# A change to a kernel

A Trainium2 kernel in raw Bass. Each change is traced through the code before it is run; then its result is given, and at the end why.

## The inputs

The reference program's inputs, by name, type and shape:

~~~text
x: float32 [64, 128, 256]
ctx_1024: float32 [64, 128, 256]
g_xattn: float32 [2]
g_ffn: float32 [2]
L0_ffn_w1: float32 [1024, 256]
L0_ffn_conv_w: float32 [1024, 1, 3]
L0_ffn_conv_b: float32 [1024]
L0_ffn_w2: float32 [256, 1024]
L1_xattn_Wq: float32 [256, 256]
L1_xattn_Wk: float32 [256, 256]
L1_xattn_Wv: float32 [256, 256]
L1_ffn_gate_weight: float32 [8, 256]
L1_ffn_e_score_correction_bias: float32 [8]
L1_ffn_gate_proj: float32 [8, 128, 256]
L1_ffn_up_proj: float32 [8, 128, 256]
L1_ffn_down_proj: float32 [8, 256, 128]
~~~

## The kernel

This version passes the check below. Parts that the changes do not touch are left out, as marked.

~~~python
from contextlib import ExitStack
import concourse.bass as bass
from concourse import mybir
F32 = mybir.dt.float32
F16 = mybir.dt.float16
ALU = mybir.AluOpType
ACT = mybir.ActivationFunctionType
AX = mybir.AxisListType
P = 128
TILES = 64
D = 256
DC = D // P
# ... lines 13 to 18 stand in the diff
UNROLL = 8
HID = 1024
HC = HID // P
GT = 4
GROUPS = TILES // GT
GW = GT * P
EXPERTS = 8
EGROUPS = 4
TOP = 2
WS = 32.0
# ... lines 29 to 31 left out
def reach(engine, semaphore, value):
    if isinstance(value, int) and value <= 0:
        return
    engine.wait_ge(semaphore, value)
# ... lines 36 to 45 left out
def inside(t, count):
    return not isinstance(t, int) or 0 <= t < count
class Shared:
    pass
def load_stage(nc, io, m, sem):
# ... lines 51 to 59 left out
    with nc.Block() as block:
        @block.sync
        def _(sp):
            for c in range(chunks):
                sp.dma_start(m.x[:, c * per:(c + 1) * per, :], x_view[:, c * per:(c + 1) * per, :]).then_inc(x_in[c], 16)
            for c in range(chunks):
                sp.dma_start(m.ctx[:, c * per:(c + 1) * per, :], ctx_view[:, c * per:(c + 1) * per, :]).then_inc(ctx_in[c], 16)
            sp.wait_ge(ctx_in[0], 16)
        @block.scalar
        def _(act):
            act.dma_start(m.gates[:, 0:2], io["g_xattn"].rearrange("(a n) -> a n", a=1).broadcast_to([P, 2])).then_inc(gates_in, 16)
            act.dma_start(m.gates[:, 2:4], io["g_ffn"].rearrange("(a n) -> a n", a=1).broadcast_to([P, 2])).then_inc(gates_in, 16)
            act.wait_ge(gates_in, 32)
            nc.scalar.activation(m.tanh_gates[:, :], m.gates[:, :], ACT.Tanh).then_inc(tanh_made, 1)
            act.wait_ge(tanh_made, 1)
        @block.gpsimd
        def _(pool):
            nc.gpsimd.memset(m.ident32[:, :], 1.0).then_inc(const_made, 1)
            pool.wait_ge(const_made, 1)
            nc.gpsimd.affine_select(out=m.ident32[:, :], in_=m.ident32[:, :], pattern=[[-1, P]], compare_op=ALU.is_equal,
                                    fill=0.0, base=0, channel_multiplier=1).then_inc(const_made, 1)
            pool.wait_ge(const_made, 2)
            nc.gpsimd.tensor_copy(m.ident16[:, :], m.ident32[:, :]).then_inc(const_made, 1)
            nc.gpsimd.memset(m.ones32[:, :], 1.0).then_inc(const_made, 1)
            pool.wait_ge(const_made, 4)
        @block.vector
        def _(dve):
            for c in range(chunks):
                dve.wait_ge(x_in[c], 16)
                with dve.Fori(c * per // UNROLL, (c + 1) * per // UNROLL) as j:
                    for u in range(UNROLL):
                        nc.vector.bn_stats(m.stats[:, j * UNROLL + u, :], m.x[:, j * UNROLL + u, :])
def deviation_stage(nc, m, sem, name, start_loads=None):
# ... lines 93 to 96 left out
    with nc.Block() as block:
        if start_loads is not None:
            @block.sync
            def _(sp):
                start_loads(sp)
        @block.vector
        def _(dve):
            even_mean, even_dev, odd_mean, odd_dev = (m.stats[:, :, k] for k in (1, 2, 4, 5))
            nc.vector.tensor_tensor(m.mean2[:, :], even_mean, odd_mean, ALU.add).then_inc(joined, 1)
            nc.vector.tensor_tensor(m.root[:, :], even_mean, odd_mean, ALU.subtract).then_inc(joined, 1)
            nc.vector.tensor_tensor(m.rstd2[:, :], even_dev, odd_dev, ALU.add).then_inc(joined, 1)
            dve.wait_ge(joined, 3)
            nc.vector.tensor_scalar(m.mean2[:, :], m.mean2[:, :], 0.5, None, ALU.mult).then_inc(joined, 1)
            nc.vector.scalar_tensor_tensor(out=m.root[:, :], in0=m.root[:, :], scalar=D / 4.0, in1=m.root[:, :],
                                           op0=ALU.mult, op1=ALU.mult).then_inc(joined, 1)
            dve.wait_ge(joined, 5)
            nc.vector.tensor_tensor(m.rstd2[:, :], m.rstd2[:, :], m.root[:, :], ALU.add).then_inc(joined, 1)
            dve.wait_ge(joined, 6)
            nc.vector.tensor_scalar(m.rstd2[:, :], m.rstd2[:, :], 1.0 / D, LN_EPS, ALU.mult, ALU.add).then_inc(biased, 1)
            dve.wait_ge(rooted, 1)
            nc.vector.reciprocal(m.rstd2[:, :], m.root[:, :]).then_inc(inverted, 1)
            dve.wait_ge(inverted, 1)
        @block.scalar
        def _(act):
            act.wait_ge(biased, 1)
            nc.scalar.activation(m.root[:, :], m.rstd2[:, :], ACT.Sqrt).then_inc(rooted, 1)
def projection_weights(nc, io, m, w_hi, w_lo, psum, make_spread, sem):
    with ExitStack() as ctx:
# ... lines 125 to 128 left out
        def start_loads(sp):
            for n, name in enumerate(("L1_xattn_Wq", "L1_xattn_Wk", "L1_xattn_Wv")):
                sp.dma_start(raw[:, n, :, :], io[name].rearrange("(c p) d -> p c d", p=P)).then_inc(loaded, 16)
        deviation_stage(nc, m, sem, "deviation", start_loads)
        block = ctx.enter_context(nc.Block())
        @block.vector
        def _(dve):
            dve.wait_ge(loaded, 48)
            dve.wait_ge(hi_ok, 1)
            nc.vector.scalar_tensor_tensor(out=lo[:], in0=raw[:], scalar=WS, in1=hi[:], op0=ALU.mult, op1=ALU.subtract).then_inc(lo_ok, 1)
            for n in range(4):
                dve.wait_ge(turned, n + 1)
                dst = (w_hi, w_lo)[n // 2][:, n % 2, :]
                nc.vector.tensor_copy(dst, psum[n % 2][:, 0:6 * P]).then_inc(copied, 1)
            dve.wait_ge(copied, 4)
        @block.scalar
        def _(act):
            act.wait_ge(loaded, 48)
            nc.scalar.activation(hi[:], raw[:], ACT.Copy, scale=WS).then_inc(hi_ok, 1)
        @block.gpsimd
        def _(pool):
            make_spread(pool)
        @block.tensor
        def _(pe):
            for n in range(4):
                pe.wait_ge((hi_ok, lo_ok)[n // 2], 1)
                reach(pe, copied, n - 1)
                src = (hi, lo)[n // 2]
                for k in range(6):
                    last = nc.tensor.transpose(psum[n % 2][:, k * P:(k + 1) * P],
                                               src[:, k // 2, k % 2, (n % 2) * P:(n % 2 + 1) * P], m.ident16[:, :])
                last.then_inc(turned, 1)
def attention_stage(nc, io, m, layer, sem_scope):
# ... lines 162 to 172 stand in the diff
            return ctx.enter_context(nc.psum_tensor(f"a{layer}_{name}", [P, 2048 // (4 if dt == F32 else 2)], dt))
        turn = [bank("turn0", F16), bank("turn1", F16)]
        spread = sb("spread", [P, PAIRS, P], F16)
        spread_made = sem("spread_made")
        def make_spread(pool):
            nc.gpsimd.memset(spread[:], scale * scale).then_inc(spread_made, 1)
            pool.wait_ge(spread_made, 1)
            nc.gpsimd.affine_select(out=spread[:], in_=spread[:], pattern=[[-1, PAIRS], [0, P]],
                                    compare_op=ALU.is_equal, fill=0.0, base=0, channel_multiplier=1).then_inc(spread_made, 1)
            pool.wait_ge(spread_made, 2)
            nc.gpsimd.affine_select(out=spread[:], in_=spread[:], pattern=[[-1, PAIRS], [0, P]],
                                    compare_op=ALU.not_equal, fill=scale * scale, base=-SLOT, channel_multiplier=1).then_inc(spread_made, 1)
            pool.wait_ge(spread_made, 3)
        if layer:
            w_hi, w_lo = sb("w_hi", [P, DC, 3 * D], F16), sb("w_lo", [P, DC, 3 * D], F16)
            projection_weights(nc, io, m, w_hi, w_lo, turn, make_spread, sem)
        else:
            deviation_stage(nc, m, sem, "deviation")
        score = [bank(f"score{n}") for n in range(1 if layer else 2)]
# ... lines 192 to 241 stand in the diff
                    make_spread(pool)
        with nc.Block() as block:
            if layer:
                @block.sync
                def _(sp):
                    sp.wait_ge(cl_ok, 3 * EXPERTS)
# ... lines 248 to 253 stand in the diff
                    reach(pe, neg_ok, t + 1)
                    nc.tensor.transpose(score[-1][:, :].bitcast(F16)[:, 0:P], neg_max[:, u % 2, :, :].rearrange("p r n -> p (r n)"),
                                        m.ident16[:, :]).then_inc(m_turn, 1)
                def do_scores(t, u, g, after_turn):
                    if g == 0:
                        reach(pe, q_copied, t + 1)
                        reach(pe, k_copied, t + 1)
                    reach(pe, max_ok, t * NG + (g + 1 - len(score)))
                    if g == len(score) - 1 and after_turn:
# ... lines 263 to 269 left out
                def do_scores_t(t, u, g):
                    if g == 0:
                        reach(pe, m_copied, t + 1)
                    reach(pe, exp_ok, t * NG + (g - 1))
                    for k in range(HG):
                        h, half = head_of(g, k)
                        r = SLOT * half
                        dst = score_t[g % 2][:, k * P:(k + 1) * P]
                        nc.tensor.matmul(dst, k_turned[r:r + SLOT, u % 4, h // 2, :], q_turned[r:r + SLOT, u % 4, h // 2, :],
                                         start=True, stop=False)
# ... lines 280 to 302 stand in the diff
                                                   m.ident16[:, :])
                    last.then_inc(signal, 1)
                def turn_q(i, t, u):
                    reach(pe, ql_ok, t + 1)
                    if layer and inside(i - 1, TILES):
                        reach(pe, s_copied, i)
                    else:
                        reach(pe, q_copied, t)
                    turn_stack(turn[0], q_stack[:, u % 2, :, :, :], q_turn)
                def turn_k(t, u):
                    reach(pe, kl_ok, t + 1)
                    reach(pe, k_copied, t)
                    turn_stack(turn[1], k_stack[:, u % KR, :, :, :], k_turn)
                if layer:
                    parts = ((0, w_hi), (0, w_lo), (2, w_hi))
                    def project(dst, first, cols, u, source, signal):
                        for n, (part, w) in enumerate(parts):
                            for c in range(DC):
# ... lines 321 to 329 stand in the diff
                    uT, uS, uE, uV = ((u - lag) % UNROLL for lag in (TL, SL, EL, VL))
                    if run_exps:
                        turn_maxima(i - EL, uE)
                    if run_project:
                        reach(pe, s_copied, i)
# ... lines 335 to 348 stand in the diff
                            reach(pe, cl_ok, i + 1)
                            if run_turn:
                                reach(pe, q_copied, i - (TL - 1))
                            else:
                                reach(pe, s_copied, i)
                            for n in range(4 * DC):
                                last = nc.tensor.transpose(turn[0][:, n * P:(n + 1) * P],
                                                           split[:, u % 2, n // DC, (n % DC) * P:(n % DC + 1) * P], m.ident16[:, :])
                            last.then_inc(s_turn, 1)
                        if run_values and g == 3:
                            for values_g in range(NG):
                                do_values(i - VL, uV, values_g)
                        if run_exps:
                            do_scores_t(i - EL, uE, g)
                        if g == (1 if layer else 2) and run_turn:
                            turn_k(i - TL, uT)
                run_steps(pe, step, UNROLL, head, TILES, last_lag)
            @block.vector
            def _(dve):
                def take_max(t, g):
                    reach(dve, scores_ok, t * NG + (g + 1))
                    nc.vector.tensor_reduce(maxes[:, g * HG:(g + 1) * HG],
# ... lines 371 to 399 stand in the diff
                    if layer and inside(i - 2, TILES):
# ... lines 401 to 428 stand in the diff
                        take_max(i - SL, 3)
                        reach(dve, max_ok, (i - SL) * NG + NG)
                        nc.vector.tensor_scalar(neg_max[:, uS % 2, :, 0:PAIRS].rearrange("p r (a k) -> p r a k", k=HG),
                                                maxes[:, :].rearrange("p (a r k) -> p r a k", r=2, k=HG), -1.0 / (scale * scale), None,
                                                ALU.mult).then_inc(neg_ok, 1)
# ... lines 434 to 447 stand in the diff
                nc.scalar.preload_act_table(ACT.Exp)
                def do_exp(t, u, g):
# ... lines 450 to 459 stand in the diff
                    if not layer and isinstance(i, int) and i == head - 1:
                        for loaded in m.ctx_in[1:]:
                            act.wait_ge(loaded, 16)
                    if inside(i, TILES):
                        if layer:
# ... lines 465 to 472 stand in the diff
                        nc.scalar.activation(q_stack[:, (u - 1) % 2, :, 0:2, :], twice(q_ps[:, 0:D]), ACT.Relu).then_inc(qh_ok, 1)
                    if run_exps:
                        do_exp(i - EL, uE, 0)
# ... lines 476 to 485 stand in the diff
                        reach(act, k_turn, i - (TL - 1))
                        nc.scalar.activation(k_turned[:, (u - TL) % 4, :, :], turn[1][:, :].rearrange("p (n k) -> p n k", k=P), ACT.Copy).then_inc(k_copied, 1)
                    if run_exps:
# ... lines 489 to 504 stand in the diff
                            nc.gpsimd.tensor_tensor(split[:, u % 2, 3, :], m.ctx[:, i, :], split[:, u % 2, 1, :],
# ... lines 506 to 519 stand in the diff
    with ExitStack() as ctx:
        def sem(name):
            return ctx.enter_context(nc.semaphore(f"b_{name}"))
        def sb(name, shape, dt=F32):
            return ctx.enter_context(nc.sbuf_tensor(f"b_{name}", shape, dt))
        def bank(name, dt=F32):
            return ctx.enter_context(nc.psum_tensor(f"b_{name}", [P, 2048 // (4 if dt == F32 else 2)], dt))
        turn = [bank("turn0", F16), bank("turn1", F16)]
        hid = [bank("hid0"), bank("hid1")]
        out = [bank("out0"), bank("out1")]
# ... lines 530 to 537 left out
        with ExitStack() as prep:
# ... lines 539 to 545 left out
            def start_loads(sp):
                sp.dma_start(raw[0][:].rearrange("p (c d) -> p c d", c=HC), io["L0_ffn_w1"].rearrange("(c p) d -> p c d", p=P)).then_inc(w1_in, 16)
                sp.dma_start(raw[1][:].rearrange("p (c d) -> p c d", c=DC), io["L0_ffn_w2"].rearrange("(c p) d -> p c d", p=P)).then_inc(w_in, 16)
                with nc.allow_non_contiguous_dma(reason="small"):
                    sp.dma_start(taps[:], io["L0_ffn_conv_w"].rearrange("(c p) a k -> p c (a k)", p=P)).then_inc(taps_in, 16)
                    sp.dma_start(conv_b[:], io["L0_ffn_conv_b"].rearrange("(c p) -> p c", p=P)).then_inc(taps_in, 16)
# ... lines 552 to 554 left out
            def _(pe):
                pe.wait_ge(rows_ok, 2)
                nc.tensor.matmul(peaks[:, 0:2], m.ones32[:, :], rows[:, :], start=True, stop=True).then_inc(total_ok, 1)
                pe.wait_ge(chain, 13)
                for n in range(4):
                    reach(pe, copied, n - 1)
                    for k in range(8):
                        q = (n % 2) * 8 + k
                        a, b = (q % HC, q // HC) if n < 2 else (q % DC, q // DC)
                        width = D if n < 2 else HID
                        last = nc.tensor.transpose(turn[n % 2][:, k * P:(k + 1) * P],
                                                   tern[n // 2][:, a * width + b * P:a * width + (b + 1) * P], m.ident16[:, :])
                    last.then_inc(turned, 1)
            @block.vector
            def _(dve):
# ... lines 570 to 575 left out
                nc.vector.tensor_reduce(rows[:, 0:1], raw[0][:], AX.X, ALU.add, apply_absolute_value=True).then_inc(rows_ok, 1)
                dve.wait_ge(w_in, 16)
                nc.vector.tensor_reduce(rows[:, 1:2], raw[1][:], AX.X, ALU.add, apply_absolute_value=True).then_inc(rows_ok, 1)
# ... lines 579 to 591 left out
                for n in range(4):
                    dve.wait_ge(turned, n + 1)
                    dst = w1t[:, n % 2, :] if n < 2 else w2t[:, 4 * (n % 2):4 * (n % 2) + 4, :].rearrange("p c d -> p (c d)")
                    nc.vector.tensor_copy(dst, turn[n % 2][:, :]).then_inc(copied, 1)
                dve.wait_ge(copied, 4)
        normed = sb("normed", [P, GT, D])
# ... lines 598 to 611 left out
        (norm_ok, in_ok, deq_ok, hi_ok, lo_ok, t_turn, t_copied, hid_ok, tap_r, tap_l, conv_ok, hidden_ok,
         peak_ok, peak_turn, mid_ok, diag_ok, spread_ok, mult_ok, ints_ok, out_ok, fin_ok) = (sem(n) for n in (
             "norm_ok", "in_ok", "deq_ok", "hi_ok", "lo_ok", "t_turn", "t_copied", "hid_ok", "tap_r", "tap_l", "conv_ok",
             "hidden_ok", "peak_ok", "peak_turn", "mid_ok", "diag_ok", "spread_ok", "mult_ok", "ints_ok", "out_ok", "fin_ok"))
        with nc.Block() as block:
            @block.tensor
            def _(pe):
# ... lines 619 to 628 left out
                def second_product(t, half):
# ... lines 630 to 637 left out
                    if half == 1:
                        last.then_inc(out_ok, 1)
# ... lines 640 to 668 left out
            def _(dve):
                def convolve(t, u, c):
                    reach(dve, tap_l, t * HC + (c + 1))
                    dst = hidden[:, u % 2, c, :].rearrange("p (t k) -> p t k", k=P)[:, :, 0:P - 1]
                    nc.vector.scalar_tensor_tensor(out=dst, in0=hid[c % 2][:, :].rearrange("p (t k) -> p t k", k=P)[:, :, 1:P],
                                                   scalar=taps[:, c, 2:3], in1=dst, op0=ALU.mult, op1=ALU.add).then_inc(tap_r, 1)
                def largest(t, u, half):
                    last = half == 1
                    reach(dve, hidden_ok, t * HC + (HC if last else HC // 2))
                    dst = peak_half if last else peak_t
                    src = hidden[:, u % 2, half * HC // 2:(half + 1) * HC // 2, :].rearrange("p c k -> p k c")
                    nc.vector.tensor_reduce(dst[:, :], src, AX.X, ALU.max, apply_absolute_value=True).then_inc(peak_ok, 1)
# ... lines 681 to 683 left out
                def rescale(t, u, c):
                    if c == POOL_CHUNKS:
                        reach(dve, scales_ok, t + 1)
                    nc.vector.tensor_tensor(hidden[:, u % 2, c, :], hidden[:, u % 2, c, :], scales[:, :], ALU.mult).then_inc(mult_ok, 1)
                def round_hidden(t, u, n):
# ... lines 689 to 695 left out
                    nc.vector.tensor_scalar(ints[:, c, :], hidden[:, u % 2, c, :], MAGIC, MAGIC, ALU.add, ALU.subtract).then_inc(ints_ok, 1)
                def token_scales(t, u):
# ... lines 698 to 702 left out
                    nc.vector.reciprocal(scale_mid[:], peak_mid[:]).then_inc(mid_ok, 1)
# ... lines 704 to 738 left out
                def step(j, u):
                    for c in range(HC + 2):
                        if c < HC and inside(j - 1, GROUPS):
                            convolve(j - 1, u - 1, c)
                        if c == 1 and inside(j - 3, GROUPS):
                            t = j - 3
                            reach(dve, out_ok, t + 1)
                            for k in range(GT):
                                x = m.x[:, t * GT + k, :]
                                last = nc.vector.scalar_tensor_tensor(out=x, in0=out[k // 2][:, (k % 2) * D:(k % 2 + 1) * D],
# ... lines 749 to 771 left out
            def _(act):
                nc.scalar.preload_act_table(ACT.Silu)
                def split(j):
# ... lines 775 to 805 left out
            def _(pool):
                def step(j, u):
                    for c in range(HC):
                        if inside(j - 1, GROUPS):
# ... lines 810 to 812 left out
                            dst = hidden[:, (u - 1) % 2, c, :].rearrange("p (t k) -> p t k", k=P)[:, :, 1:P]
# ... lines 814 to 833 left out
def expert_stage(nc, io, m):
    lag, head = 2, 2
    with ExitStack() as ctx:
        def sem(name):
            return ctx.enter_context(nc.semaphore(f"e_{name}"))
        def sb(name, shape, dt=F32):
            return ctx.enter_context(nc.sbuf_tensor(f"e_{name}", shape, dt))
        def bank(name, dt=F32):
            return ctx.enter_context(nc.psum_tensor(f"e_{name}", [P, 2048 // (4 if dt == F32 else 2)], dt))
# ... lines 843 to 845 left out
        wt = {name: sb(f"{name}_t", [P, 2, DC, EXPERTS * P], F16) for name in ("gate", "up")}
# ... lines 847 to 853 left out
        with ExitStack() as prep:
# ... lines 855 to 866 left out
            def _(pool):
# ... lines 868 to 882 left out
            def _(act):
                for n in range(4):
                    if n < 3:
                        act.wait_ge(loaded[n], 16 if n < 2 else 32)
                        nc.scalar.activation(hi[n][:], raw[n], ACT.Copy, scale=WS).then_inc(hi_made, 1)
                    for c in range(DC if n else 0):
                        act.wait_ge(hi_turned, 2 * (n - 1) + c + 1)
                        dst, blocks = turned_to(n - 1, 0, c)
                        nc.scalar.activation(dst, blocks(turn[c][:, :]), ACT.Copy).then_inc(hi_copied, 1)
                act.wait_ge(hi_copied, 6)
            @block.vector
            def _(dve):
                for n in range(4):
# ... lines 896 to 900 left out
                    for c in range(DC if n else 0):
                        dve.wait_ge(lo_turned, 2 * (n - 1) + c + 1)
                        dst, blocks = turned_to(n - 1, 1, c)
# ... lines 904 to 913 left out
            def _(pe):
                for n in range(3):
                    for part, (made, turned, copied, dst, src) in enumerate((
                            (hi_made, hi_turned, hi_copied, turn, hi), (lo_made, lo_turned, lo_copied, turn_lo, lo))):
                        pe.wait_ge(made, n + 1)
                        for c in range(DC):
                            reach(pe, copied, 2 * n + c - 1)
                            for e in range(EXPERTS):
                                last = nc.tensor.transpose(dst[c][:, e * P:(e + 1) * P], src[n][:, e, c * P:(c + 1) * P], m.ident16[:, :])
                            last.then_inc(turned, 1)
        normed = sb("normed", [P, GT, D])
# ... lines 925 to 945 left out
        with nc.Block() as block:
            @block.sync
            def _(sp):
                view = io["out"].rearrange("b s d -> s b d")
                def step(j, u):
                    if inside(j - 2, GROUPS):
                        t = j - 2
                        reach(sp, fin_ok, t + 1)
                        sp.dma_start(view[:, (t * GT):(t * GT) + GT, :] if isinstance(t, int) else view[:, bass.ds(t * GT, GT), :],
                                     m.x[:, (t * GT):(t * GT) + GT, :] if isinstance(t, int) else m.x[:, bass.ds(t * GT, GT), :]).then_inc(stored, 16)
                run_steps(sp, step, 2, head, GROUPS, lag)
                sp.wait_ge(stored, 16 * GROUPS)
            @block.tensor
            def _(pe):
# ... lines 960 to 967 left out
                def down(t, e):
# ... lines 969 to 972 left out
                    for k in range(GT):
                        dst = out[k // 2][:, (k % 2) * D:(k % 2 + 1) * D]
# ... lines 975 to 1031 left out
            def _(dve):
# ... lines 1033 to 1084 left out
                def step(j, u):
# ... lines 1086 to 1091 left out
                    for e in range(EXPERTS):
                        if inside(j - 1, GROUPS):
                            expert(j - 1, u - 1, e)
                        if e == 0 and inside(j - 2, GROUPS):
                            t = j - 2
                            reach(dve, down_ok, t * EXPERTS + EXPERTS)
                            for k in range(GT):
                                x = m.x[:, t * GT + k, :]
                                last = nc.vector.scalar_tensor_tensor(out=x, in0=out[k // 2][:, (k % 2) * D:(k % 2 + 1) * D],
# ... lines 1101 to 1114 left out
            def _(act):
# ... lines 1116 to 1137 left out
            def _(pool):
                def step(j, u):
                    if inside(j, GROUPS):
                        reach(pool, hi_ok, j + 1)
                        nc.gpsimd.tensor_tensor(n_parts[:, 1, :, :], normed[:], n_parts[:, 0, :, :], ALU.subtract).then_inc(lo_ok, 1)
                    for e in range(EXPERTS):
                        if inside(j - 1, GROUPS):
                            reach(pool, ahi_ok, (j - 1) * EXPERTS + (e + 1))
                            nc.gpsimd.tensor_tensor(a_parts[:, e % 2, 1, :], act3[:, e % 2, :], a_parts[:, e % 2, 0, :],
                                                    ALU.subtract).then_inc(alo_ok, 1)
                run_steps(pool, step, 2, head, GROUPS, lag)
def build_program(nc, io):
    with ExitStack() as ctx:
        m = Shared()
        def sb(name, shape, dt=F32):
            return ctx.enter_context(nc.sbuf_tensor(name, shape, dt))
        def sem(name):
            return ctx.enter_context(nc.semaphore(name))
        m.x = sb("x", [P, TILES, D])
        m.gates, m.tanh_gates = sb("gates", [P, 4]), sb("tanh_gates", [P, 4])
        m.ident32, m.ident16 = sb("ident32", [P, P]), sb("ident16", [P, P], F16)
        m.ones32 = sb("ones32", [P, P])
        m.stats = sb("stats", [P, TILES, 6])
        m.mean2 = sb("mean", [P, TILES])
        m.root = sb("root", [P, TILES])
        m.rstd2 = sb("rstd", [P, TILES])
        m.rstd, m.mean = m.rstd2[:, :], m.mean2[:, :]
        m.router_raw, m.router_bias = sb("router_raw", [P, DC, EXPERTS]), sb("router_bias", [P, EXPERTS])
        m.ctx = sb("ctx", [P, TILES, D])
# ... lines 1167 to 1170 left out
        m.rstd, m.mean = (v[:, :].rearrange("p (j k) -> p j k", k=GT) for v in (m.rstd2, m.mean2))
        bitnet_stage(nc, io, m)
        m.rstd, m.mean = m.rstd2[:, :], m.mean2[:, :]
        attention_stage(nc, io, m, 1, sem)
        deviation_stage(nc, m, sem, "dev3")
        m.rstd, m.mean = (v[:, :].rearrange("p (j k) -> p j k", k=GT) for v in (m.rstd2, m.mean2))
# ... lines 1177 to 1195 left out
~~~

## The check

Each version is built for the chip and then run in the instruction-level simulator with its race detector on. The run must end, and the outputs must be finite and agree with the reference within bounds. A version can fail by a data race, a semaphore race, a deadlock, NaN or inf, wrong values, a read of memory that it has not written, or a refusal by the build. The simulator fills memory that was never written with NaN and refuses most reads of bytes that still belong to an earlier tile.

## Change 1, to the kernel above

~~~diff
--- before.py
+++ after.py
@@ -13,6 +13,7 @@
 HEADS = 16
 DH = D // HEADS
 SLOT = 4 * DH
+VW = 2 * DH
 HG = 4
 NG = HEADS // HG
 PAIRS = HEADS // 2
@@ -162,11 +163,14 @@
     L = layer
     scale = WS if layer else 1.0
     TL, SL, EL, VL = (n + L for n in (1, 2, 3, 4))
-    last_lag = 1 + VL
+    FL, last_lag = VL + 1, VL + 2
     head = UNROLL * (-(-last_lag // UNROLL))
     with ExitStack() as ctx:
+        held = []
+        ctx.callback(lambda: nc.clear_and_free_semaphores(held))
         def sem(name):
-            return ctx.enter_context(nc.semaphore(f"a{layer}_{name}"))
+            held.append(nc.alloc_semaphore(f"a{layer}_{name}"))
+            return held[-1]
         def sb(name, shape, dt):
             return ctx.enter_context(nc.sbuf_tensor(f"a{layer}_{name}", shape, dt))
         def bank(name, dt=F32):
@@ -192,50 +196,49 @@
         score_t = [bank("score_t0"), bank("score_t1")]
         out = bank("out")
         if layer:
-            q_ps, kv_ps = bank("q_ps"), bank("kv_ps")
+            q_ps, kv_ps, out_t = bank("q_ps"), bank("kv_ps"), out
         else:
-            unread = bank("unread")
-        KR, NR = (2, 1) if layer else (UNROLL, 2)
+            out_t = bank("out_t")
+        KR, VR = 2, (4 if layer else UNROLL)
         q_stack = sb("q_stack", [P, 2, HEADS, 4, DH], F16)
         k_stack = sb("k_stack", [P, KR, HEADS, 4, DH], F16)
         q_turned = sb("q_turned", [P, 4, HEADS // 2, P], F16)
         k_turned = sb("k_turned", [P, 4, HEADS // 2, P], F16)
-        normed = sb("normed", [P, NR, D], F32)
-        exp32 = sb("exp32", [P, NG, HG * P], F32)
-        exp_hi = sb("exp_hi", [P, 2, NG, HG, P], F16)
-        exp_lo = sb("exp_lo", [P, 2, NG, HG, P], F16)
+        normed = sb("normed", [P, 2, D], F32)
+        v_pad = sb("v_pad", [P, VR, HEADS, VW], F32)
+        exp32 = sb("exp32", [P, 2, NG, HG * P], F32)
+        out_t_sb = sb("out_t_sb", [P, NG, P], F32)
         maxes = sb("maxes", [P, HEADS], F32)
         neg_max = sb("neg_max", [P, 2, 2, SLOT], F16)
         neg_max_t = sb("neg_max_t", [P, 2, P], F16)
         rsum = sb("rsum", [P, HEADS], F32)
-        mixed = sb("mixed", [P, HEADS, DH], F32)
+        mixed = sb("mixed", [P, 2, D], F32)
         gate = sb("gate", [P, 1], F32)
         if layer:
             split = sb("split", [P, 2, 4, D], F16)
             split_t = sb("split_t", [P, 2, 4 * DC, P], F16)
-            v_hi = sb("v_hi", [P, UNROLL, HEADS, DH + 1], F16)
-            v_lo = sb("v_lo", [P, UNROLL, HEADS, DH], F16)
         made, nf_ok, qh_ok, ql_ok, kh_ok, kl_ok = (sem(n) for n in ("made", "nf_ok", "qh_ok", "ql_ok", "kh_ok", "kl_ok"))
         q_turn, k_turn, m_turn = sem("q_turn"), sem("k_turn"), sem("m_turn")
         q_copied, k_copied, m_copied = sem("q_copied"), sem("k_copied"), sem("m_copied")
         scores_ok, max_ok, neg_ok = sem("scores_ok"), sem("max_ok"), sem("neg_ok")
-        scores_t_ok, exp_ok, exp_lo_ok = sem("scores_t_ok"), sem("exp_ok"), sem("exp_lo_ok")
-        values_ok, out_read, fin_ok = sem("values_ok"), sem("out_read"), sem("fin_ok")
+        scores_t_ok, exp_ok, v_ok = sem("scores_t_ok"), sem("exp_ok"), sem("v_ok")
+        values_ok, evicted, out_ok, rsum_ok, out_read, fin_ok = (sem(n) for n in (
+            "values_ok", "evicted", "out_ok", "rsum_ok", "out_read", "fin_ok"))
         if layer:
             nh_ok, nl_ok, ch_ok, cl_ok = sem("nh_ok"), sem("nl_ok"), sem("ch_ok"), sem("cl_ok")
-            s_turn, s_copied, q_proj, kv_proj, vl_ok = sem("s_turn"), sem("s_copied"), sem("q_proj"), sem("kv_proj"), sem("vl_ok")
+            s_turn, s_copied, q_proj, kv_proj = sem("s_turn"), sem("s_copied"), sem("q_proj"), sem("kv_proj")
         with nc.Block() as block:
             @block.vector
             def _(dve):
                 nc.vector.memset(q_stack[:, :, :, 3, :], 0.0).then_inc(made, 1)
                 nc.vector.memset(neg_max[:], 0.0).then_inc(made, 1)
                 nc.vector.memset(k_stack[:, :, :, 3, :], 0.0).then_inc(made, 1)
-                dve.wait_ge(made, 3)
+                nc.vector.memset(v_pad[:], 0.0).then_inc(made, 1)
+                dve.wait_ge(made, 4)
                 nc.vector.memset(k_stack[:, :, :, 3, 0:1], 1.0).then_inc(made, 1)
+                nc.vector.memset(v_pad[:, :, :, DH:DH + 1], 1.0).then_inc(made, 1)
                 nc.vector.tensor_scalar(gate[:], m.tanh_gates[:, layer:layer + 1], 1.0 / scale, None, ALU.mult).then_inc(made, 1)
-                if layer:
-                    nc.vector.memset(v_hi[:, :, :, DH:DH + 1], 1.0).then_inc(made, 1)
-                dve.wait_ge(made, 5 + L)
+                dve.wait_ge(made, 7)
             if not layer:
                 @block.gpsimd
                 def _(pool):
@@ -248,6 +251,7 @@
                     load_experts(nc, sp, io, m)
             heads = lambda ap: ap.rearrange("p (h d) -> p h d", h=HEADS)
             twice = lambda ap: ap.rearrange("p (h a d) -> p h a d", h=HEADS, a=1).broadcast_to([P, HEADS, 2, DH])
+            block_of = lambda g: 2 * (g % 2) + g // 2
             @block.tensor
             def _(pe):
                 def turn_maxima(t, u):
@@ -280,23 +284,26 @@
                         last = nc.tensor.matmul(dst, spread[r:r + SLOT, h // 2, :], neg_max_t[r:r + SLOT, u % 2, :], start=False, stop=True)
                     last.then_inc(scores_t_ok, 1)
                 def do_values(t, u, g):
-                    reach(pe, exp_lo_ok, t * NG + (g + 1))
+                    reach(pe, exp_ok, t * NG + (g + 1))
                     if g == 0:
-                        reach(pe, out_read, t)
+                        reach(pe, v_ok, t + 1)
+                        if layer:
+                            reach(pe, out_read, t)
+                        else:
+                            reach(pe, evicted, t)
                     for k in range(HG):
                         h, _ = head_of(g, k)
-                        c = h * (DH + 1)
-                        dst = out
-                        if layer:
-                            vh, vl = v_hi[:, u, h, :], v_lo[:, u, h, :]
-                        else:
-                            one = k_stack[:, u, h, :, :].rearrange("p a d -> p (a d)")
-                            vh, vl = one[:, 2 * DH:3 * DH + 1], one[:, DH:2 * DH]
-                        nc.tensor.matmul(dst[:, c:c + DH + 1], exp_hi[:, u % 2, g, k, :], vh, start=True, stop=False)
-                        nc.tensor.matmul(dst[:, c:c + DH], exp_hi[:, u % 2, g, k, :], vl, start=False, stop=False)
-                        last = nc.tensor.matmul(dst[:, c:c + DH + 1], exp_lo[:, u % 2, g, k, :], vh, start=False, stop=True)
+                        last = nc.tensor.matmul(out_t[VW * k:VW * (k + 1), block_of(g) * P:(block_of(g) + 1) * P], v_pad[:, u % VR, h, :],
+                                                exp32[:, u % 2, g, k * P:(k + 1) * P], start=True, stop=True)
                     if g == NG - 1:
                         last.then_inc(values_ok, 1)
+                def turn_out(t):
+                    reach(pe, evicted, t + 1)
+                    if not layer:
+                        reach(pe, out_read, t)
+                    for n in range(NG):
+                        last = nc.tensor.transpose(out[:, n * P:(n + 1) * P], out_t_sb[:, n, :], m.ident32[:, :])
+                    last.then_inc(out_ok, 1)
                 def turn_stack(dst, stack, signal):
                     for n in range(PAIRS):
                         last = nc.tensor.transpose(dst[:, n * P:(n + 1) * P], stack[:, 2 * n:2 * n + 2, :, :].rearrange("p h a d -> p (h a d)"),
@@ -321,9 +328,6 @@
                                 last = nc.tensor.matmul(dst[:, 0:cols], split_t[:, u % 2, (part + source) * DC + c, :],
                                                         w[:, c, first:first + cols], start=(n == 0 and c == 0), stop=(n == 2 and c == DC - 1))
                         last.then_inc(signal, 1)
-                def keep_busy():
-                    for n in range(2):
-                        nc.tensor.matmul(unread[:, :], m.ident16[:, :], spread[:, 0:HG, :].rearrange("p n k -> p (n k)"), start=True, stop=True)
                 def step(i, u):
                     run_turn, run_scores, run_exps, run_values = (inside(i - lag, TILES) for lag in (TL, SL, EL, VL))
                     run_project = layer and inside(i - 1, TILES)
@@ -335,14 +339,14 @@
                         reach(pe, ql_ok, i - 1)
                         project(q_ps, 0, D, (u - 1) % UNROLL, 0, q_proj)
                     for g in range(NG):
-                        if not layer and g % 2 == 0:
-                            keep_busy()
                         if run_scores:
                             do_scores(i - SL, uS, g, run_exps)
+                        if g == 0 and inside(i - FL, TILES):
+                            turn_out(i - FL)
                         if g == 1 and run_turn:
                             turn_q(i, i - TL, uT)
                         if g == 2 and run_project:
-                            reach(pe, vl_ok, i - 1)
+                            reach(pe, v_ok, i - 1)
                             project(kv_ps, D, 2 * D, (u - 1) % UNROLL, 1, kv_proj)
                         if g == 3 and layer and inside(i, TILES):
                             reach(pe, nl_ok, i + 1)
@@ -371,29 +375,21 @@
                                             score[g % len(score)][:, :].rearrange("p (h k) -> p h k", h=HG),
                                             AX.X, ALU.max).then_inc(max_ok, 1)
                 def step(i, u):
-                    run_stats = inside(i - 1 - VL, TILES)
                     run_front, run_project = inside(i, TILES), layer and inside(i - 1, TILES)
-                    run_turn, run_scores, run_exps, run_values = (inside(i - lag, TILES) for lag in (TL, SL, EL, VL))
-                    uT, uS, uE, uV = ((u - lag) % UNROLL for lag in (TL, SL, EL, VL))
+                    run_turn, run_scores, run_exps, run_fin = (inside(i - lag, TILES) for lag in (TL, SL, EL, FL))
+                    uT, uS, uE, uF = ((u - lag) % UNROLL for lag in (TL, SL, EL, FL))
                     if run_exps:
                         reach(dve, m_turn, i - (EL - 1))
                         nc.vector.tensor_copy(neg_max_t[:, uE % 2, :], score[-1][:, :].bitcast(F16)[:, 0:P]).then_inc(m_copied, 1)
-                    if run_stats:
-                        t = i - (1 + VL)
-                        reach(dve, out_read, t + 1)
-                        nc.vector.scalar_tensor_tensor(out=m.x[:, t, :], in0=mixed[:].rearrange("p h d -> p (h d)"), scalar=gate[:, 0:1],
-                                                       in1=m.x[:, t, :], op0=ALU.mult, op1=ALU.add).then_inc(fin_ok, 1)
                     if run_front:
                         if layer:
-                            reach(dve, nh_ok, i)
-                            reach(dve, nl_ok, i)
+                            reach(dve, nh_ok, i - 1)
+                            reach(dve, nl_ok, i - 1)
                         else:
                             reach(dve, qh_ok, i - 1)
                             reach(dve, ql_ok, i - 1)
-                        nc.vector.tensor_scalar(normed[:, u % NR, :], m.x[:, i, :], m.mean[:, bass.ds(i, 1)], m.rstd[:, bass.ds(i, 1)],
+                        nc.vector.tensor_scalar(normed[:, u % 2, :], m.x[:, i, :], m.mean[:, bass.ds(i, 1)], m.rstd[:, bass.ds(i, 1)],
                                                 ALU.subtract, ALU.mult).then_inc(nf_ok, 1)
-                    if run_stats:
-                        reach(dve, fin_ok, t * 3 + 2)
                     if run_scores:
                         reach(dve, neg_ok, i - SL)
                         take_max(i - SL, 0)
@@ -401,28 +397,30 @@
                         reach(dve, kh_ok, i - 1)
                         nc.vector.scalar_tensor_tensor(out=k_stack[:, (u - 2) % 2, :, 1, :], in0=heads(kv_ps[:, 0:D]), scalar=0.0,
                                                        in1=k_stack[:, (u - 2) % 2, :, 0, :], op0=ALU.max, op1=ALU.subtract).then_inc(kl_ok, 1)
-                        nc.vector.scalar_tensor_tensor(out=v_lo[:, (u - 2) % UNROLL, :, :], in0=heads(kv_ps[:, D:2 * D]), scalar=0.0,
-                                                       in1=v_hi[:, (u - 2) % UNROLL, :, 0:DH], op0=ALU.max, op1=ALU.subtract).then_inc(vl_ok, 1)
+                        reach(dve, values_ok, i - 5)
+                        nc.vector.tensor_scalar(v_pad[:, (u - 2) % VR, :, 0:DH], heads(kv_ps[:, D:2 * D]), 0.0, gate[:, 0:1],
+                                                ALU.max, ALU.mult).then_inc(v_ok, 1)
                     if run_project:
                         reach(dve, qh_ok, i)
                         nc.vector.scalar_tensor_tensor(out=q_stack[:, (u - 1) % 2, :, 2, :], in0=heads(q_ps[:, 0:D]), scalar=0.0,
                                                        in1=q_stack[:, (u - 1) % 2, :, 0, :], op0=ALU.max, op1=ALU.subtract).then_inc(ql_ok, 1)
                     if run_scores:
                         take_max(i - SL, 1)
-                    if run_stats:
-                        nc.vector.bn_stats(m.stats[:, t, :], m.x[:, t, :]).then_inc(fin_ok, 1)
+                    if run_fin:
+                        t = i - FL
+                        reach(dve, out_ok, t + 1)
+                        sums = out[:, :].rearrange("p (n d) -> p n d", d=VW)
+                        nc.vector.reciprocal(rsum[:, :], sums[:, :, DH]).then_inc(rsum_ok, 1)
                     if run_turn:
                         reach(dve, q_turn, i - (TL - 1))
                         nc.vector.tensor_copy(q_turned[:, uT % 4, :, :], turn[0][:, :].rearrange("p (n k) -> p n k", k=P)).then_inc(q_copied, 1)
-                    if run_front:
-                        if layer:
-                            reach(dve, nh_ok, i + 1)
-                            nc.vector.tensor_tensor(split[:, u % 2, 2, :], normed[:, u % NR, :], split[:, u % 2, 0, :],
-                                                    ALU.subtract).then_inc(nl_ok, 1)
-                        else:
-                            reach(dve, qh_ok, i + 1)
-                            nc.vector.tensor_tensor(q_stack[:, u % 2, :, 2, :], heads(normed[:, u % NR, :]), q_stack[:, u % 2, :, 0, :],
-                                                    ALU.subtract).then_inc(ql_ok, 1)
+                    if run_fin:
+                        reach(dve, rsum_ok, t + 1)
+                        reach(dve, fin_ok, t - 1)
+                        nc.vector.tensor_tensor(mixed[:, uF % 2, :].rearrange("p (n r d) -> p r n d", r=2, d=DH),
+                                                out[:, :].rearrange("p (r n d) -> p r n d", r=2, d=VW)[:, :, :, 0:DH],
+                                                rsum[:, :].rearrange("p (r n) -> p r n", r=2)[:, :, :, None].broadcast_to([P, 2, PAIRS, DH]),
+                                                ALU.mult).then_inc(out_read, 1)
                     if run_scores:
                         take_max(i - SL, 2)
                     if run_scores:
@@ -434,14 +432,10 @@
                     if layer and run_front:
                         reach(dve, s_turn, i + 1)
                         nc.vector.tensor_copy(split_t[:, u % 2, :, :], turn[0][:, :].rearrange("p (n k) -> p n k", k=P)).then_inc(s_copied, 1)
-                    if run_values:
-                        t = i - VL
-                        reach(dve, values_ok, t + 1)
-                        sums = out[:, 0:HEADS * (DH + 1)].rearrange("p (h d) -> p h d", h=HEADS)
-                        nc.vector.reciprocal(rsum[:, :], sums[:, :, DH]).then_inc(fin_ok, 1)
-                        reach(dve, fin_ok, t * 3 + 1)
-                        nc.vector.tensor_tensor(mixed[:], sums[:, :, 0:DH], rsum[:, :, None].broadcast_to([P, HEADS, DH]),
-                                                ALU.mult).then_inc(out_read, 1)
+                    if inside(i - last_lag, TILES):
+                        t = i - last_lag
+                        reach(dve, fin_ok, t + 1)
+                        nc.vector.bn_stats(m.stats[:, t, :], m.x[:, t, :])
                 run_steps(dve, step, UNROLL, head, TILES, last_lag)
             @block.scalar
             def _(act):
@@ -450,10 +444,7 @@
                     reach(act, scores_t_ok, t * NG + (g + 1))
                     if g == 0:
                         reach(act, values_ok, t - 1)
-                    reach(act, exp_lo_ok, t * NG + (g - NG + 1))
-                    nc.scalar.activation(exp32[:, g, :], score_t[g % 2][:, :], ACT.Exp, scale=DH ** -0.5 / (scale * scale))
-                    nc.scalar.activation(exp_hi[:, u % 2, g, :, :].rearrange("p h q -> p (h q)"), score_t[g % 2][:, :],
-                                         ACT.Exp, scale=DH ** -0.5 / (scale * scale)).then_inc(exp_ok, 1)
+                    nc.scalar.activation(exp32[:, u % 2, g, :], score_t[g % 2][:, :], ACT.Exp, scale=DH ** -0.5 / (scale * scale)).then_inc(exp_ok, 1)
                 def step(i, u):
                     run_exps = inside(i - EL, TILES)
                     uE = (u - EL) % UNROLL
@@ -465,8 +456,8 @@
                             reach(act, s_turn, i - 1)
                             nc.scalar.activation(split[:, u % 2, 1, :], m.ctx[:, i, :], ACT.Copy).then_inc(ch_ok, 1)
                         else:
-                            reach(act, values_ok, i - 7)
-                            nc.scalar.activation(k_stack[:, u, :, 0:3:2, :], twice(m.ctx[:, i, :]), ACT.Copy).then_inc(kh_ok, 1)
+                            reach(act, k_turn, i - 1)
+                            nc.scalar.activation(k_stack[:, u % KR, :, 0:3:2, :], twice(m.ctx[:, i, :]), ACT.Copy).then_inc(kh_ok, 1)
                     if layer and inside(i - 1, TILES):
                         reach(act, q_proj, i)
                         reach(act, k_turn, i - 2)
@@ -476,10 +467,10 @@
                     if inside(i, TILES):
                         reach(act, nf_ok, i + 1)
                         if layer:
-                            nc.scalar.activation(split[:, u % 2, 0, :], normed[:, u % NR, :], ACT.Copy).then_inc(nh_ok, 1)
+                            nc.scalar.activation(split[:, u % 2, 0, :], normed[:, u % 2, :], ACT.Copy).then_inc(nh_ok, 1)
                         else:
                             reach(act, q_turn, i - 1)
-                            nc.scalar.activation(q_stack[:, u % 2, :, 0:2, :], twice(normed[:, u % NR, :]), ACT.Copy).then_inc(qh_ok, 1)
+                            nc.scalar.activation(q_stack[:, u % 2, :, 0:2, :], twice(normed[:, u % 2, :]), ACT.Copy).then_inc(qh_ok, 1)
                     if run_exps:
                         do_exp(i - EL, uE, 1)
                     if inside(i - TL, TILES):
@@ -489,16 +480,18 @@
                         do_exp(i - EL, uE, 2)
                     if layer and inside(i - 1, TILES):
                         reach(act, kv_proj, i)
-                        nc.scalar.activation(k_stack[:, (u - 1) % 2, :, 0:3:2, :], twice(kv_ps[:, 0:D]), ACT.Relu)
-                        reach(act, values_ok, i - 7)
-                        nc.scalar.activation(v_hi[:, (u - 1) % UNROLL, :, 0:DH], heads(kv_ps[:, D:2 * D]), ACT.Relu).then_inc(kh_ok, 1)
+                        nc.scalar.activation(k_stack[:, (u - 1) % 2, :, 0:3:2, :], twice(kv_ps[:, 0:D]), ACT.Relu).then_inc(kh_ok, 1)
                     if run_exps:
                         do_exp(i - EL, uE, 3)
+                    if inside(i - VL, TILES):
+                        t = i - VL
+                        reach(act, values_ok, t + 1)
+                        reach(act, out_ok, t)
+                        nc.scalar.activation(out_t_sb[:].rearrange("p n k -> p (n k)"), out_t[:, :], ACT.Copy).then_inc(evicted, 1)
                 run_steps(act, step, UNROLL, head, TILES, last_lag)
             @block.gpsimd
             def _(pool):
                 def step(i, u):
-                    uE = (u - EL) % UNROLL
                     if inside(i, TILES):
                         if layer:
                             reach(pool, ch_ok, i + 1)
@@ -506,14 +499,21 @@
                                                     ALU.subtract).then_inc(cl_ok, 1)
                         else:
                             reach(pool, kh_ok, i + 1)
-                            nc.gpsimd.tensor_tensor(k_stack[:, u, :, 1, :], heads(m.ctx[:, i, :]), k_stack[:, u, :, 0, :],
+                            nc.gpsimd.tensor_tensor(k_stack[:, u % KR, :, 1, :], heads(m.ctx[:, i, :]), k_stack[:, u % KR, :, 0, :],
                                                     ALU.subtract).then_inc(kl_ok, 1)
-                    if inside(i - EL, TILES):
-                        for g in range(NG):
-                            reach(pool, exp_ok, (i - EL) * NG + (g + 1))
-                            nc.gpsimd.tensor_tensor(exp_lo[:, uE % 2, g, :, :].rearrange("p h q -> p (h q)"), exp32[:, g, :],
-                                                    exp_hi[:, uE % 2, g, :, :].rearrange("p h q -> p (h q)"),
-                                                    ALU.subtract).then_inc(exp_lo_ok, 1)
+                            nc.gpsimd.tensor_tensor(v_pad[:, u % VR, :, 0:DH], heads(m.ctx[:, i, :]),
+                                                    gate[:, 0:1, None].broadcast_to([P, HEADS, DH]), ALU.mult).then_inc(v_ok, 1)
+                            reach(pool, qh_ok, i + 1)
+                            nc.gpsimd.tensor_tensor(q_stack[:, u % 2, :, 2, :], heads(normed[:, u % 2, :]), q_stack[:, u % 2, :, 0, :],
+                                                    ALU.subtract).then_inc(ql_ok, 1)
+                    if layer and inside(i, TILES):
+                        reach(pool, nh_ok, i + 1)
+                        nc.gpsimd.tensor_tensor(split[:, u % 2, 2, :], normed[:, u % 2, :], split[:, u % 2, 0, :],
+                                                ALU.subtract).then_inc(nl_ok, 1)
+                    if inside(i - FL, TILES):
+                        t = i - FL
+                        reach(pool, out_read, t + 1)
+                        nc.gpsimd.tensor_tensor(m.x[:, t, :], m.x[:, t, :], mixed[:, (u - FL) % 2, :], ALU.add).then_inc(fin_ok, 1)
                 run_steps(pool, step, UNROLL, head, TILES, last_lag)
 def bitnet_stage(nc, io, m):
     lag, head = 3, 4
~~~

### Trace

1. The hunks, in order:
   - `VW = 2 * DH`, which is 32.
   - `FL = VL + 1` and `last_lag = VL + 2`. Semaphores are now allocated into `held` and released by one callback.
   - Bank `unread` becomes `out_t`; layer 1 aliases `out_t` to `out`. `KR` becomes 2. `v_pad`, a two-slot `exp32`, `out_t_sb` and a two-slot `mixed` are new; `exp_hi`, `exp_lo`, `v_hi` and `v_lo` go. `made` now reaches 7.
   - PE: `do_values` is fp32 and writes `out_t`; `turn_out` is added and `keep_busy` removed.
   - DVE: v goes to `v_pad`; the finish moves to lag FL and `bn_stats` to `last_lag`.
   - ACT: one Exp per group, a new eviction, `k_stack` indexed by `u % KR`.
   - Pool: takes the v product, the q and normed low parts, and the residual add.

2. Space. Layer 0 changed buffers before: k_stack 16, normed 2, exp32/hi/lo 24, mixed 1, so 43 KiB. After: k_stack 4, normed 2, v_pad 16, exp32 16, out_t_sb 2, mixed 2, so 42 KiB. Layer 1 before: 1 + 24 + 1 + 4.25 + 4 = 34.25 KiB; after: 2 + 8 + 16 + 2 + 2 = 30 KiB. Neither grows. Banks in layer 0: turn 2, score 2, score_t 2, out, out_t = 8. In layer 1: 2 + 1 + 2 + 1 + 2 = 8. Both fit.

3. Initialisation. Four memsets, wait 4, then three more increments, wait 7: the count agrees. `v_pad` column 16 gets 1.0 after the zero fill is complete, and columns 17 to 31 stay zero. Later writers touch only `0:DH`. `gate` is written here, one block ahead of its readers.

4. Is the head layout consistent? The `neg_max` line puts max index (a, r, k) at row r, column a*4+k, so g = 2a + r, n = 4a + k, half r. `block_of(g)` is 2r + a, so the column group in `out` after the transpose is 8r + 4a + k = 8r + n. `mixed` is viewed `(n r d)`, so head 2n + r takes group 8r + n, and `rsum` is viewed `(r n)` likewise. The body of `head_of` is left out, but the printed pairing of `h // 2` and `half` fits h = 2n + r. With g=3, k=2: block 3, group 14, r=1, n=6, head 13. The mapping holds.

5. Are the new PE operands legal? `out_t[VW*k:VW*(k+1), 128 columns]` starts at partition 0, 32, 64 or 96, M = 32, K = 128, N = 128, all fp32. The Trainium skill's tensor-engine page says an output's start partition picks the column tile at those four values. Each matmul is complete in itself (`start=True, stop=True`), so clearing a quadrant's bits in the bank loses no partial sum. Sixteen pieces fill 128 partitions by 512 columns, so the eviction reads only written bytes. The transpose uses fp32 data, `ident32` and an fp32 bank. The DVE product has one PSUM input and three free dimensions. Pool operands are all in SBUF.

6. Values. Layer 0: numerator column is sum(exp·gate·ctx), denominator sum(exp·1), and the quotient is added to x. Layer 1: kv_ps carries WS and gate is tanh/WS, with relu first by `max`; the scale cancels. The gate was formerly applied at the end, so the algebra is the same.

7. `v_pad` reuse, layer 0, eight slots. Pool writes tile i after `kh_ok >= i+1`. ACT waited `k_turn >= i-1`, that is tile i-2, turned in PE step i-1. Values of tile i-8 ran in PE step i-4. The PSUM page states matmuls start and complete in program order, so the old read is done. For i=8: tile 0 read in step 4, wait met in step 7. Closed. Layer 1, four slots: DVE writes tile i-2 after `values_ok >= i-5`, so tile i-6 is done. At i=6 it waits 1, tile 0. Closed.

8. Other reuse.
   - `exp32`: ACT waits `values_ok >= t-1`, so tile t-2 is finished before its slot is rewritten.
   - `normed`: DVE waits both high and low counts at i-1, so tile i-2 is consumed by ACT and Pool.
   - `k_stack` with two slots: `k_turn >= i-1` before writing tile i. Pool's low part follows `kh_ok`.
   - `q_stack` low part on Pool follows `qh_ok`, whose writer waited `q_turn >= i-1`.
   - `mixed`: `fin_ok >= t-1` frees tile t-2.
   - `out_t_sb`: ACT waits `out_ok >= t`.
   - `rsum`: written on `out_ok >= t+1`, which follows `out_read >= t` in either layer.

9. PSUM conflicts. Layer 0: values(t) waits `evicted >= t`, and `turn_out(t)` waits `out_read >= t`. Layer 1 on one bank: values(t), eviction on `values_ok >= t+1`, `turn_out` on `evicted >= t+1`, DVE on `out_ok`, and values(t+1) on `out_read >= t+1`. The chain is closed. `kv_ps`: ACT's k read is ordered before DVE's by `kh_ok`, and the next projection waits `v_ok >= i-1`. That wait covers the lost `vl_ok`.

10. Can the lags deadlock in layer 1? PE step i, g=0 `turn_out(i-6)` needs ACT's eviction at the end of step i-1, which needs values in PE step i-1. PE g=2 projection needs DVE's v write in step i, which needs `kh_ok >= i-1` from ACT step i-1 and values from PE step i-1. PE g=3 values(i-5) needs `out_read >= i-5`, made by DVE step i after max 1 and `out_ok` from g=0; scores 0 and 1 precede it. `nl_ok >= i+1` comes from Pool before its own `out_read` wait of that step. DVE's last wait, `fin_ok` for tile i-7, is Pool step i-1. All edges point backward.

11. First and last trips. `last_lag` is 6 or 7, so `head` stays 8. Layer 0 tile 63: values at step 67, turn and add at 68, `bn_stats` at 69 = 63 + 6. Layer 1 ends at step 70. Pool's `t` and DVE's `uF` give the same mixed parity.

12. Does residual add collide with DVE on `m.x`? Tile t's normed read precedes `out_read` on DVE, and `bn_stats` waits `fin_ok >= t+1`. No overlap.

13. Semaphore release: the callback runs when `attention_stage` leaves its stack, so it runs after every block of the stage has closed. No printed wait on these names follows. How the builder orders the clear against the next stage is not printed, so no fault can be drawn from it.

14. Weighing: nothing found fails on a printed line. The riskiest access is Pool's layer 0 `v_pad` write with no direct `values_ok` wait; `reach(act, k_turn, i - 1)` closes it through PE order. The bulk semaphore clear remains a residual doubt. The forecast is a pass.

Verdict before the run: it passes the check (chance of passing: 77 in 100).

### Result

The version failed with a semaphore race.

~~~text
SemaphoreRace: SP (I-3966) increments semaphore 122:b_w1_in from 0 to 16 but is not ordered after Pool (I-3962), which cleared it: on hardware the increment may land before that and be discarded.
~~~

## Trying a fix

The message says SP (I-3966) raises semaphore 122, now `b_w1_in`, from 0 to 16 without being ordered after Pool (I-3962), which cleared it. The change put the stage's semaphores into `held`; `ctx.callback` runs `clear_and_free_semaphores(held)` when `attention_stage` leaves its stack, after its blocks. The names can then be given out again, and 122 likely comes from layer 0's list. `bitnet_stage` follows, and SP's first load signals `b_w1_in` at once. No printed line makes SP wait for Pool, so the 16 can precede the clear and be lost. The callback set this off; trace step 13 left it as a doubt. A repair can order release before reuse. The scoped `nc.semaphore`, used in the passing version and the other stages, supplies that at both layer exits.

~~~diff
--- before.py
+++ after.py
@@ -167,9 +167,6 @@
     head = UNROLL * (-(-last_lag // UNROLL))
     with ExitStack() as ctx:
-        held = []
-        ctx.callback(lambda: nc.clear_and_free_semaphores(held))
         def sem(name):
-            held.append(nc.alloc_semaphore(f"a{layer}_{name}"))
-            return held[-1]
+            return ctx.enter_context(nc.semaphore(f"a{layer}_{name}"))
         def sb(name, shape, dt):
             return ctx.enter_context(nc.sbuf_tensor(f"a{layer}_{name}", shape, dt))
~~~

The release returns to the form with which the unchanged kernel passed this same stage boundary, for both layers, so SP should no longer outrun Pool's clear. The new data path keeps its counts, buffers and waits, and no space is added. The main risk is a fault in layer 1, which comes after the stop and whose single `out` bank was checked only by reading. Its chain of `values_ok`, `evicted`, `out_ok` and `out_read` appears closed. Chance of passing: 88 in 100.

The patched version stopped with an error in the simulator.

~~~text
RuntimeError: Attempt to update semaphore #142 e_w_zero but uncleared and last updated by a0_out_read
~~~

### A second try, on top of the first

The first try named the race rightly, but its patch fell short: Pool's clear went with the callback. The message says semaphore 142, now `e_w_zero`, is uncleared and was last updated by `a0_out_read`. So scoped `nc.semaphore` likely frees without clearing, and used numbers come back only when fresh ones run out. The change adds `v_ok`, `evicted`, `out_ok` and `rsum_ok` and drops `exp_lo_ok`: three more in layer 0, and two in layer 1, where `vl_ok` also goes. Five more in all likely bring reuse into the expert stage. The clear must therefore stay, and every engine must be ordered behind it. A repair can be a signal from Pool after the clear, on a semaphore outside `held`, awaited by the other engines before the next stage; doing it in the release callback covers both layers.

~~~diff
--- before.py
+++ after.py
@@ -167,6 +167,21 @@
     head = UNROLL * (-(-last_lag // UNROLL))
     with ExitStack() as ctx:
+        held = []
+        fence = sem_scope(f"a{layer}_fence")
+        def release():
+            nc.clear_and_free_semaphores(held)
+            with nc.Block() as block:
+                @block.gpsimd
+                def _(pool):
+                    nc.gpsimd.memset(m.ones32[:, :], 1.0).then_inc(fence, 1)
+                    pool.wait_ge(fence, 1)
+                for engine in (block.sync, block.scalar, block.vector, block.tensor):
+                    @engine
+                    def _(e):
+                        e.wait_ge(fence, 1)
+        ctx.callback(release)
         def sem(name):
-            return ctx.enter_context(nc.semaphore(f"a{layer}_{name}"))
+            held.append(nc.alloc_semaphore(f"a{layer}_{name}"))
+            return held[-1]
         def sb(name, shape, dt):
             return ctx.enter_context(nc.sbuf_tensor(f"a{layer}_{name}", shape, dt))
~~~

Pool clears, then its memset raises `fence`; SP and the others wait for 1, so the load on `b_w1_in` follows the clear. The memset rewrites the 1.0 that `ones32` already holds, in a block of its own. Two lasting semaphores are added, while each layer's whole list returns cleared. Risks are the left-out call that passes `sem_scope` for layer 0, how the detector orders a clear against Pool's next instruction, and an unseen fault in layer 1. Chance of passing: 77 in 100.

The patched version passed the check.

The run confirms that both layers end and the check passes with `held` cleared in bulk and `fence` behind it; it was not run on a chip. This cures the fault: every engine waits for Pool's signal after the clear. It costs one semaphore and one meeting point per layer.

"The scoped `nc.semaphore` ... supplies that" was false, a guess at code not printed; "The clear must therefore stay" was not shown, as fewer names went untried. Nor was it shown that "every engine must be ordered behind it": the message names SP alone, and its rule speaks of an engine that increments a reused number. The call that runs `start_loads` in `bitnet_stage` and the body of `clear_and_free_semaphores` are not printed; that SP raises `b_w1_in` and that Pool clears it come from the message.

## Why change 1 failed

The deciding rule is the message's: an increment has to be ordered after the clear of its semaphore, or it may be discarded. The Trainium skill's overview says that engines run in parallel and synchronise only through semaphores. The clear stood outside the stage's blocks, after the last of them, with no printed order between it and SP's first load.

Before the change these lines had no bulk clear to outrun. The second run gives a companion rule: a semaphore number that an earlier name left raised has to be cleared before its first update under a new name. Scoped release left one uncleared. That the unchanged kernel escaped because it used fewer numbers is likely, but the allocator is not printed.

A chip would be exposed: a lost increment would leave a wait on `w1_in` short, a possible hang. That wait is on left-out lines.

The trace in hindsight. Step 13 went wrong. It reached the callback, said that it "runs after every block of the stage has closed" and that "No printed wait on these names follows", then dropped the matter because the builder's ordering "is not printed". It checked old names only. A freed number can return under a new name, so the place to look was the next stage's first increments, above all a DMA on SP with no wait ahead of it.

Step 14 then called the clear a "residual doubt" and ranked Pool's `v_pad` write above it.

Step 1 listed the new allocation but did not count it: three more names in layer 0 and two more in layer 1. That count may bear on the second run, where reuse reached `e_w_zero`, but the allocator is not printed.

Step 7's layer 1 count is right: for tile i-2 with four slots, the earlier tenant is tile i-6, and `values_ok >= i-5` is exactly its completion. Step 2's space totals and bank counts also stand.

To carry over. When a change clears and frees semaphores, find the first later increment of each semaphore that may take over one of those numbers, in whichever stage and on whichever engine, and look for an order that puts it after the clear.
